# A change to a kernel

A Trainium2 kernel in raw Bass. Each change is traced through the code before it is run; then its result is given, and at the end why.

## The inputs

From the reference program:

~~~python
kernel_name = 'mk_gnn_preln_d4_gnn_r16_1c521f'
~~~

The reference program's inputs, by name, type and shape:

~~~text
x: float32 [3125, 256]
src: int32 [103125]
dst: int32 [103125]
edge_attr_18: float32 [103125, 18]
edge_attr_64: float32 [103125, 64]
edge_type_8: int32 [103125]
edge_weight: float32 [103125]
L0_gnn_Wqkv: float32 [256, 512]
L0_gnn_bqkv: float32 [512]
L0_gnn_Wk_rpe: float32 [18, 128]
L0_gnn_bk_rpe: float32 [128]
L0_gnn_Wq_rpe: float32 [18, 128]
L0_gnn_bq_rpe: float32 [128]
L1_gnn_Wq: float32 [256, 256]
L1_gnn_bq: float32 [256]
L1_gnn_Wk: float32 [256, 256]
L1_gnn_bk: float32 [256]
L1_gnn_Wv: float32 [256, 256]
L1_gnn_bv: float32 [256]
L1_gnn_We: float32 [64, 32]
L1_gnn_be: float32 [32]
L1_gnn_Wo: float32 [256, 256]
L1_gnn_bo: float32 [256]
L1_gnn_ln1_g: float32 [256]
L1_gnn_ln1_b: float32 [256]
L1_gnn_ln2_g: float32 [256]
L1_gnn_ln2_b: float32 [256]
L1_gnn_W1: float32 [256, 1024]
L1_gnn_b1: float32 [1024]
L1_gnn_W2: float32 [1024, 256]
L1_gnn_b2: float32 [256]
L1_gnn_alpha: float32 [1]
L1_gnn_beta: float32 [1]
L2_gnn_weight: float32 [8, 256, 256]
L2_gnn_gamma: float32 [256]
L2_gnn_beta: float32 [256]
L3_gnn_W: float32 [256, 256]
L3_gnn_attn_l: float32 [4, 64]
L3_gnn_attn_r: float32 [4, 64]
L3_gnn_bias: float32 [256]
~~~

## The kernel

This version passes the check below. Parts that the changes do not touch are left out, as marked.

~~~python
from contextlib import ExitStack, contextmanager
import concourse.bass as bass
from concourse import mybir
F32 = mybir.dt.float32
BF16 = mybir.dt.bfloat16
I32 = mybir.dt.int32
ALU = mybir.AluOpType
ACT = mybir.ActivationFunctionType
AX_X = mybir.AxisListType.X
P = 128
N, DIM, E = 3125, 256, 103125
BN = P - 2
NB = -(-N // BN)
NR = NB * BN
LAST = N - (NB - 1) * BN
# ... lines 16 to 20 left out
T = 856
STEPS = T // G
PAIRS = G // 2
# ... lines 24 to 34 left out
GROUP = 5
# ... lines 36 to 58 left out
            def sem(name):
                s = nc.alloc_semaphore(f"{label}_{name}")
                sems.append(s)
                return s
# ... lines 63 to 72 left out
def build_constants(nc, C):
    with phase(nc, "const") as ph:
        pool_step = ph.sem("pool_step")
        with ph.block() as block:
            @block.gpsimd
            def _(pool):
# ... lines 79 to 103 left out
                for i in range(2):
                    link(pool.memset(C.columns[:, 1, BN + i:BN + i + 1], float(BN + 1 - i)))
# ... lines 106 to 116 left out
def sort_all(nc, C, A, x, by_src, by_dst, projected, kv0, q0):
# ... lines 118 to 140 left out
    def fill_blank(eng, order):
        eng.dma_start(order.rec[0:EP].rearrange("(s p c) w -> p s (c w)", p=P, c=G),
                      order.blank[:].rearrange("p c w -> p (c w)").unsqueeze(1).to_broadcast([P, STEPS, G * order.width])
# ... lines 144 to 148 left out
    with phase(nc, "sort") as ph:
# ... lines 150 to 176 left out
        duo_hi = ph.sbuf("duo_hi", [1, STEPS])
        duo_lo = ph.sbuf("duo_lo", [1, STEPS])
# ... lines 179 to 219 left out
        with ph.block() as block:
# ... lines 221 to 251 left out
            def _(dve):
# ... lines 253 to 255 left out
                for i, K in enumerate(keys_of):
# ... lines 257 to 259 left out
                    link(dve, dve.scalar_tensor_tensor(out=lo_i[:], in0=hi_i[:], scalar=-float(BN), in1=K.key[:], op0=ALU.mult, op1=ALU.add))
# ... lines 261 to 278 left out
        def position_ones(dve, K, hi_out, lo_out, cols, ready):
            for out, digit, size in ((hi_out, K.hi_b, NB), (lo_out, K.lo_b, P)):
                dve.tensor_tensor(out, iota_twice[:, 0:size, :].unsqueeze(1).to_broadcast([P, HALF, size, 2]),
                                  digit[:, cols].rearrange("p (m i) -> p m i", i=2).unsqueeze(2).to_broadcast([P, HALF, size, 2]),
                                  ALU.is_equal).then_inc(ready, 1)
        def lay_out(dve, O, counts, done):
# ... lines 285 to 300 left out
            duo = duo_at[:].rearrange("o (s m) -> o m s", m=PAIRS)
# ... lines 302 to 310 left out
        with ph.block() as block:
# ... lines 312 to 341 left out
            def _(sp):
                full = (NB - 1) * BN
                sp.wait_ge(x_cleared, 2)
                sp.dma_start(x[0:BN, 0:NB - 1, :], A["x"][0:full].rearrange("(b p) w -> p b w", p=BN)).then_inc(x_in, 16)
# ... lines 346 to 367 left out
        def scatter(K, attr_dram, words, beside):
# ... lines 369 to 388 left out
            with ph.block() as block:
# ... lines 390 to 407 left out
                def _(pool):
                    pool.wait_ge(O.blanked, 16)
                    def body(j, b, ahead, tail):
                        pool.wait_ge(words_ready, at(j, b)(1, 1))
                        pool.wait_ge(attrs_in[b // 2], j * 16 + (32 if tail else 16))
                        for d in range(PAIRS):
                            pool.wait_ge(pos_ready, at(j, b)(PAIRS, d + 1))
# ... lines 415 to 422 left out
                def _(act):
# ... lines 424 to 444 left out
                    def body(j, b, ahead, tail):
                        n = at(j, b)
                        for d in range(PAIRS):
                            act.wait_ge(table_moved, n(PAIRS, d + 1))
                            act.wait_ge(looked_up, n(G, 2 * d))
                            act.copy(table[0:NB, (d + 1) % 2, :], ps[0:NB, TABLE, 0:P]).then_inc(table_ready, 1)
                            if ahead and d == 0:
                                if not opening(j, b, 1):
                                    act.wait_ge(pos_ready, n(PAIRS, 0))
# ... lines 454 to 462 left out
                def _(dve):
# ... lines 464 to 474 left out
                    def body(j, b, ahead, tail):
                        n, u = at(j, b), b % 2
                        for h in range(2):
                            dve.wait_ge(keys_ready, n(2, h + 1))
                            for c in range(4 * h, 4 * h + 4):
                                first, mates = (0, P) if c % 2 else (1, 0)
                                end = P * (c % 4) + P
                                last = dve.scalar_tensor_tensor(out=junk[:, c, 0:P + mates].rearrange("p (t e) -> p t e", e=P),
                                                                in0=ps[:, 4 + h, end - P - mates:end].rearrange("p (t e) -> p t e", e=P),
                                                                scalar=key_cur[:, u, c:c + 1], in1=earlier[:, first:2, :],
# ... lines 485 to 499 left out
                def _(pe):
# ... lines 501 to 512 left out
                    def keys(j, b, h, first=False):
                        pe.wait_ge(seg_ready, at(j, b)(1, 1))
                        if not first:
# ... lines 516 to 524 left out
                    def body(j, b, ahead, tail):
                        n, u = at(j, b), b % 2
                        pe.wait_ge(turned_copied, n(2, 2))
                        for d in range(PAIRS):
                            pe.wait_ge(table_ready, n(PAIRS, d + 1))
# ... lines 530 to 545 left out
                    pe.wait_ge(table_ready, PAIRS * ISTEPS + 1)
# ... lines 547 to 668 left out
        class SecondPass:
            @staticmethod
            def store(sp, j):
                sp.wait_ge(qkv_staged, j * 2 + 2)
                sp.sem_inc(stores_begun, 1)
                sp.dma_start(kv0[bass.ds(j * BN, BN), :], kv_row[0:BN, :]).then_inc(kv_stored, 16)
# ... lines 675 to 759 left out
            @block.sync
            def _(sp):
                with nc.allow_non_contiguous_dma(reason="one word per tile"):
                    for i, K in enumerate(keys_of):
                        O = K.order
                        seg_word = O.rec[0:EP].rearrange("(t q) w -> q t w", q=P)[:, :, O.words["seg"]]
                        whole = (TB - 1) * P
                        sp.dma_start(K.seg_head[:, 0:TB - 1], seg_word[0, 0:whole].rearrange("(k p) -> p k", p=P)).then_inc(head_in[i], 16)
                        sp.dma_start(K.seg_head[0:TLAST, TB - 1:TB], seg_word[0, whole:T].rearrange("(t o) -> t o", o=1)).then_inc(head_in[i], 16)
                        sp.dma_start(K.seg_prev[1:P, 0:1], seg_word[P - 1, 0:P - 1].rearrange("(t o) -> t o", o=1)).then_inc(head_in[i], 16)
                        sp.dma_start(K.seg_prev[:, 1:TB - 1], seg_word[P - 1, P - 1:whole - 1].rearrange("(k p) -> p k", p=P)).then_inc(head_in[i], 16)
                        sp.dma_start(K.seg_prev[0:TLAST, TB - 1:TB], seg_word[P - 1, whole - 1:T - 1].rearrange("(t o) -> t o", o=1)).then_inc(head_in[i], 16)
            @block.vector
            def _(dve):
                for i, K in enumerate(keys_of):
                    dve.wait_ge(head_in[i], 16 * 5)
                    dve.tensor_tensor(K.seg_prev[:], K.seg_prev[:], K.seg_head[:], ALU.is_equal).then_inc(cont_step, 1)
                    dve.wait_ge(cont_step, 2 * i + 1)
                    dve.tensor_tensor(K.order.cont_key[:], K.seg_prev[:], K.seg_head[:], ALU.mult).then_inc(cont_step, 1)
                for i, K in enumerate(keys_of):
                    dve.wait_ge(cont_rows, i + 1)
                    dve.tensor_copy(K.order.cont_all[:, 0:512], ps[:, 2 * i, :])
                    dve.tensor_copy(K.order.cont_all[:, 512:TB * P], ps[:, 2 * i + 1, 0:TB * P - 512])
            @block.tensor
            def _(pe):
                for i, K in enumerate(keys_of):
                    pe.wait_ge(cont_step, 2 * i + 2)
                    for k in range(TB):
                        last = pe.matmul(ps[:, 2 * i + k // 4, P * (k % 4):P * (k % 4) + P],
                                         K.order.cont_key[:, k:k + 1].to_broadcast([P, P]), C.ident[:], start=True, stop=True)
                    last.then_inc(cont_rows, 1)
class Consts:
    pass
def make_constants(nc, ctx):
    def sb(name, shape, dt=F32):
        return ctx.enter_context(nc.sbuf_tensor(name, shape, dt))
    C = Consts()
    C.psum = ctx.enter_context(nc.psum_tensor("banks", [P, 8, 512], F32))
    C.ident, C.ident_b = sb("ident", [P, P]), sb("ident_b", [P, P], BF16)
    C.lower, C.upper = sb("lower", [P, P]), sb("upper", [P, P])
    C.ones, C.to_next = sb("ones", [P, P]), sb("to_next", [P, P])
    C.zeros_b = sb("zeros_b", [P, P], BF16)
    C.iota, C.iota_i, C.iota_b = sb("iota", [P, P]), sb("iota_i", [P, P], I32), sb("iota_b", [P, P], BF16)
    C.columns, C.minus_p = sb("columns", [P, 2, P]), sb("minus_p", [P, 1])
    C.far_blank = sb("far_blank", [P, DIM + 2 * MOST_HEADS])
    C.far_blanked = nc.alloc_semaphore("far_blanked")
    return C
def make_order(nc, ctx, label, attrs, width, **words):
    def sb(name, shape, dt=F32):
        return ctx.enter_context(nc.sbuf_tensor(f"{label}_{name}", shape, dt))
    O = Order(label, attrs, width, **words)
    O.rec = nc.dram_tensor(f"{label}_records", (EP, width), F32, kind="Internal").ap()
    O.has_edges = sb("has_edges", [P, NB])
    O.duo_block = sb("duo_block", [1, STEPS], I32)
    O.cont_key, O.cont_all = sb("cont_key", [P, TB]), sb("cont_all", [P, TB * P])
    O.blank = sb("blank", [P, G, width])
    O.blanked = nc.alloc_semaphore(f"{label}_blanked")
    return O
def blocks_of(eng, O, j, b, bufs):
    word = eng.value_load(O.duo_block[0:1, bass.ds(j * bufs + b, 1)])
    return [((word >> (5 * m)) & 31).with_bounds(min_val=0, max_val=NB - 1) for m in range(PAIRS)]
def edge_layer(nc, C, L, label, tab, q, acc, weights):
    kind, H, O, koff = L.kind, L.heads, L.order, L.koff
    MW, OW, ps = L.msg_width, L.out_width, C.psum
    word0 = 0 if kind < 3 else O.attrs
    RW = O.width - word0
    seg, lo, idx = (O.words[w] - word0 for w in ("seg", "lo", "idx"))
    HG = G * H
    dh = DIM // H
    QW = L.q_width
    DU = {0: 2, 1: PAIRS, 3: 1}[kind]
    HOT = F32 if kind < 3 else BF16
    BANKS = (1, 2, 5)
    HALF_BANKS = (1, 3)
    LO_BANKS = {0: (5, 5), 1: (3, 3), 3: (3, 2)}[kind]
    SEG_BANK = {1: 0, 3: 5}.get(kind)
    SCORE_AT = (0, 2 * P) if kind == 0 else (4, P)
    EXP_AT = 3 * P if kind == 0 else 2 * P
# ... lines 838 to 844 stand in the diff
        return lambda k, o: j * (UNROLL * k) + (b * k + o)
    def size(j):
        return FINAL if isinstance(j, int) and j == ROUNDS - 1 else UNROLL
    def first_steps(j, b, n):
        return isinstance(j, int) and j * UNROLL + b < n
    def before(j, b, lag):
        if b >= lag:
            return j, b - lag
        return None if isinstance(j, int) and j == 0 else (j - 1, UNROLL + b - lag)
    def after(j, b, lead):
        if b + lead < size(j):
            return j, b + lead
        return None if isinstance(j, int) and j == ROUNDS - 1 else (j + 1, b + lead - UNROLL)
    def turn_of(j, b):
        return j * (UNROLL // BUFS) + b // BUFS
    def steps(eng, body):
        for j in repeated(eng, ROUNDS - 1):
            for b in range(UNROLL):
                body(j, b)
        for b in range(FINAL):
            body(ROUNDS - 1, b)
    def drained(body):
        for b in range(FINAL, FINAL + 3):
            body(ROUNDS - 1, b)
    def lagging(j, b, lag):
        if b < size(j):
            return before(j, b, lag)
        return (j, b - lag) if b - lag < FINAL else None
    with phase(nc, label) as ph:
        rec = ph.sbuf("rec", [P, UNROLL, G, RW])
        reci = rec[:].bitcast(I32)
        kv = ph.sbuf("kv", [P, BUFS, G, koff + OW])
        hot = ph.sbuf("hot", [P, 2, G, P])
        hot_t = ph.sbuf("hot_t", [P, 2, G, P], HOT)
        apart = ph.sbuf("apart", [P, G, P], BF16)
        off = ph.sbuf("off", [P, G, P], BF16)
        lo_b = ph.sbuf("lo_b", [P, G], BF16)
        tied = ph.sbuf("tied", [P, G])
        column = ph.sbuf("column", [P, 2, G])
        seg_wide = ph.sbuf("seg_wide", [P, G, H])
        pen = ph.sbuf("pen", [HG, 3, P + 1])
        run_max = ph.sbuf("run_max", [HG, P])
        seg_max = ph.sbuf("seg_max", [HG, P])
        last_max = ph.sbuf("last_max", [HG, P])
        below = ph.sbuf("below", [HG, P])
        expo = ph.sbuf("expo", [HG, P])
        score = ph.sbuf("score", [P, G, H])
        score_raw = ph.sbuf("score_raw", [P, G, H])
        pair_sums = ph.sbuf("pair_sums", [P, HELD, PAIRS, OW])
        if kind == 0:
            K = G // 2 * O.width
            w_attr = ph.sbuf("w_attr", [K, 2, 2 * QW])
            attr_t = ph.sbuf("attr_t", [K, 2, 2, P])
        if kind == 3:
            q_left = ph.sbuf("q_left", [P, NB, H])
            q_parts = ph.sbuf("q_parts", [P, NB, 3, H], BF16)
            right = ph.sbuf("right", [P, G, H])
        cleared = ph.sem("cleared")
        weights_in = ph.sem("weights_in")
        rec_in = [ph.sem(f"rec_in{i}") for i in range(UNROLL // LOAD)]
        gathered = [[ph.sem(f"gathered{b}{h}") for h in range(2)] for b in range(BUFS)]
        gathers_begun = ph.sem("gathers_begun")
        cols_ready = ph.sem("cols_ready")
        lo_rows = ph.sem("lo_rows")
        lo_apart = ph.sem("lo_apart")
        hot_t_ready = ph.sem("hot_t_ready")
        front_turned = ph.sem("front_turned")
        front_copied = ph.sem("front_copied")
        seg_turned = ph.sem("seg_turned")
        attrs_copied = ph.sem("attrs_copied")
        at_edges = ph.sem("at_edges")
        edges_used = ph.sem("edges_used")
        score_done = ph.sem("score_done")
        score_turned = ph.sem("score_turned")
        below_done = ph.sem("below_done")
        max_kept = ph.sem("max_kept")
        exp_done = ph.sem("exp_done")
        exp_turned = ph.sem("exp_turned")
        tail_copied = ph.sem("tail_copied")
        turns_begun = ph.sem("turns_begun")
        placed = ph.sem("placed")
        off_ready = ph.sem("off_ready")
        hot_ready = ph.sem("hot_ready")
# ... lines 928 to 934 stand in the diff
        keyed = ph.sem("keyed")
        scanned = ph.sem("scanned")
        parts_ready = ph.sem("parts_ready")
        keyed_links = {0: 2, 1: 3, 3: 1}[kind]
        with ph.block() as block:
            @block.sync
            def _(sp):
                if kind == 0:
                    sp.wait_ge(cleared, 1)
                    for c in range(G // 2):
                        for i, (w, bias) in enumerate(weights):
                            r0 = c * O.width
                            cols = slice(i * QW, i * QW + QW)
                            sp.dma_start(w_attr[r0:r0 + O.attrs, c % 2, cols], w).then_inc(weights_in, 16)
                            r0 += O.words["one"]
                            sp.dma_start(w_attr[r0:r0 + 1, c % 2, cols], bias.rearrange("(o n) -> o n", o=1)).then_inc(weights_in, 16)
                records = O.rec.rearrange("(t p) w -> p t w", p=P)
                def body(j, b):
                    if b % LOAD:
                        return
                    some = min(LOAD, size(j) - b)
                    if not first_steps(j, b, UNROLL):
                        sp.wait_ge(score_done, at(j, b)(1, some) - UNROLL)
                    sp.dma_start(rec[:, b:b + some].rearrange("p s c w -> p (s c) w"),
                                 records[:, bass.ds(j * (UNROLL * G) + b * G, some * G), word0:O.width]).then_inc(rec_in[b // LOAD], 16)
                steps(sp, body)
            @block.gpsimd
            def _(pool):
                if kind == 0:
                    pool.memset(w_attr[:], 0.0).then_inc(cleared, 1)
                def body(j, b):
                    r = b % BUFS
                    pool.wait_ge(rec_in[b // LOAD], j * 16 + 16)
                    for c in range(G):
                        if c % 4 == 0:
                            if not first_steps(j, b, BUFS):
                                pool.wait_ge(summed, at(j, b)(PAIRS, c // 2 + 2) - BUFS * PAIRS)
                            pool.sem_inc(gathers_begun, 1)
                        pool.indirect_dma_start(kv[:, r, c, 0:koff + DIM], None, tab,
                                                bass.IndirectOffsetOnAxis(ap=reci[:, b, c, idx:idx + 1], axis=0)
                                                ).then_inc(gathered[r][c // 4], 16)
                steps(pool, body)
            @block.tensor
            def _(pe):
                if kind == 0:
                    pe.wait_ge(weights_in, 16 * 16)
                if kind == 3:
                    pe.wait_ge(parts_ready, 5)
                def spread_lo(j, b, h):
                    n = at(j, b)
                    if h == 0:
                        pe.wait_ge(cols_ready, n(1, 1))
                    if kind < 3:
                        pe.wait_ge(lo_apart, n(2, h))
                    elif not first_steps(j, b, 1):
                        pe.wait_ge(lo_apart, n(2, h) - 1)
                    for c in range(4):
                        last = pe.matmul(ps[:, LO_BANKS[h], P * c:P * c + P], lo_b[:, 4 * h + c:4 * h + c + 1].to_broadcast([P, P]),
                                         C.ident_b[:], start=True, stop=True)
                    last.then_inc(lo_rows, 1)
                def front(j, b):
                    n = at(j, b)
                    spread_lo(j, b, 0)
                    if kind == 3:
                        spread_lo(j, b, 1)
                    if kind == 0:
                        pe.wait_ge(attrs_copied, n(1, 0))
                        if not first_steps(j, b, 3):
                            pe.wait_ge(below_done, n(1, 1) - 3)
                            pe.wait_ge(tail_copied, n(1, 1) - 3)
                        for u in range(2):
                            last = pe.transpose(ps[0:K, 0, P * u:P * u + P],
                                                rec[:, b, 4 * u:4 * u + 4, :].rearrange("p c w -> p (c w)"), C.ident[:])
                        last.then_inc(front_turned, 1)
                        return
                    pe.wait_ge(front_copied, n(1, 0))
                    if kind == 1 and not first_steps(j, b, 3):
                        pe.wait_ge(tail_copied, n(1, 1) - 3)
                    pe.matmul(ps[0:HG, SEG_BANK, 0:P], seg_wide[:].rearrange("p g h -> p (g h)"), C.to_next[:],
                              start=True, stop=True).then_inc(front_turned, 1)
                def turn_seg(j, b):
                    n = at(j, b)
                    pe.wait_ge(front_copied, n(1, 0))
                    if not first_steps(j, b, 4):
                        pe.wait_ge(sums_copied, n(PAIRS, 1) - 3 * PAIRS)
                    pe.matmul(ps[0:HG, 6, OW:OW + P], seg_wide[:].rearrange("p g h -> p (g h)"), C.to_next[:],
                              start=True, stop=True).then_inc(seg_turned, 1)
                def expand_half(j, b, h):
                    n = at(j, b)
                    blocks = blocks_of(pe, O, j, b, UNROLL)
                    first = HALF_BANKS[h]
                    if not first_steps(j, b, 1):
                        pe.wait_ge(edges_used, n(2, h) - 1)
                    pe.wait_ge(attrs_copied, n(1, 1))
                    for i in range(2):
                        mine = slice(K // 2 * i, K // 2 * i + K // 2)
                        pe.matmul(ps[:, first + i, :], attr_t[mine, b % 2, h, :], w_attr[mine].rearrange("k c w -> k (c w)"),
                                  start=True, stop=False, skip_group_check=True)
                    pe.wait_ge(hot_t_ready, n(2, h + 1))
                    for i in range(2):
                        rows = q[:, bass.ds(blocks[2 * h + i], 1), :].rearrange("p o w -> p (o w)")
                        for c in range(2):
                            last = pe.matmul(ps[:, first + i, 2 * QW * c + QW:2 * QW * c + 2 * QW], hot_t[:, b % 2, 4 * h + 2 * i + c, :], rows,
                                             start=False, stop=(c == 1), skip_group_check=True)
                    last.then_inc(at_edges, 1)
                def expand(j, b, pairs):
                    n = at(j, b)
                    blocks = blocks_of(pe, O, j, b, UNROLL)
# ... lines 1043 to 1050 left out
                    for m in pairs:
                        bank = BANKS[(PAIRS * b + m) % 3]
                        out = ps[:, bank, :].rearrange("p (c w) -> p c w", c=2)
                        rows = q[:, bass.ds(blocks[m], 1), :].rearrange("p o w -> p (o w)")
                        if not (isinstance(j, int) and j == 0 and PAIRS * b + m < 3):
                            pe.wait_ge(edges_used, n(PAIRS, m) - 2)
# ... lines 1057 to 1061 left out
                def turn_scores(j, b):
# ... lines 1063 to 1067 left out
                    if not first_steps(j, b, 1):
# ... lines 1069 to 1074 left out
                def turn_back(j, b):
# ... lines 1076 to 1081 left out
                    if not first_steps(j, b, 1):
                        pe.wait_ge(tail_copied, n(1, 0))
                    if kind == 0 and not first_steps(j, b, 1):
                        pe.wait_ge(sums_copied, n(PAIRS, 2) - PAIRS)
# ... lines 1086 to 1089 left out
                def sums(j, b, h):
# ... lines 1091 to 1095 left out
                    for m in (2 * h, 2 * h + 1):
# ... lines 1097 to 1100 left out
                        if not (first_steps(j, b, 1) and m < 2):
                            pe.wait_ge(sums_copied, n(PAIRS, m) - 1)
# ... lines 1103 to 1107 left out
                def with_past(j, b, m):
                    n = at(j, b)
                    block = blocks_of(pe, O, j, b, UNROLL)[m]
                    if not (first_steps(j, b, 1) and m == 0):
                        pe.wait_ge(acc_kept, n(PAIRS, m))
                    pe.matmul(ps[:, 6 + m % 2, 0:OW], C.ident[0:BN, :],
                              acc[0:BN, bass.ds(block, 1), :].rearrange("p o w -> p (o w)"), start=False, stop=True).then_inc(summed, 1)
# ... lines 1115 to 1124 left out
                def body(j, b):
                    inside = b < size(j)
# ... lines 1127 to 1156 left out
                def body_by_halves(j, b):
                    inside = b < size(j)
# ... lines 1159 to 1177 left out
                def body_by_heads(j, b):
                    inside = b < size(j)
# ... lines 1180 to 1182 left out
                        turn_scores(*older)
                    if oldest:
                        sums(*oldest, 0)
                    if ahead:
                        expand(*ahead, None)
                    if beyond:
                        front(*beyond)
                    if older:
                        if oldest:
                            pe.wait_ge(msg_done, at(*oldest)(2, 2))
                        turn_back(*older)
                    if oldest:
                        sums(*oldest, 1)
                if kind == 0:
                    body = body_by_halves
                if kind == 3:
                    body = body_by_heads
                steps(pe, body)
                drained(body)
            @block.scalar
            def _(act):
                ends_rows = C.ends[0:T, 0:OW].rearrange("(i q) w -> q i w", q=2)
                def columns(j, b):
                    act.wait_ge(rec_in[b // LOAD], j * 16 + 16)
                    act.copy(lo_b[:], rec[:, b, :, lo])
                    act.copy(seg_wide[:], rec[:, b, :, seg:seg + 1].to_broadcast([P, G, H])).then_inc(cols_ready, 1)
                def part(j, b, h):
                    act.wait_ge(lo_rows, at(j, b)(2, h + 1))
                    act.activation(apart[:, 4 * h:4 * h + 4, :], ps[:, LO_BANKS[h], :].rearrange("p (c e) -> p c e", c=4), ACT.Abs,
                                   bias=C.minus_p[:]).then_inc(lo_apart, 1)
                def hot_rows(j, b, h):
                    n = at(j, b)
                    if not first_steps(j, b, 2):
                        act.wait_ge(at_edges, n(DU, 0) - DU)
                    act.wait_ge(lo_apart, n(2, h + 1))
                    act.activation(hot_t[:, b % 2, 4 * h:4 * h + 4, :], apart[:, 4 * h:4 * h + 4, :], ACT.Relu, bias=1.0, scale=-1.0
                                   ).then_inc(hot_t_ready, 1)
                def front(j, b):
                    n = at(j, b)
                    act.wait_ge(front_turned, n(1, 1))
                    if kind == 0:
                        if not first_steps(j, b, 2):
                            act.wait_ge(at_edges, n(DU, 0) - DU)
                        act.copy(attr_t[:, b % 2], ps[0:K, 0, 0:2 * P].rearrange("k (h e) -> k h e", h=2)).then_inc(attrs_copied, 1)
                        return
                    if not first_steps(j, b, 3):
                        act.wait_ge(max_kept, n(1, 0) - 2)
                    act.mul(pen[:, b % 3, 1:P], ps[0:HG, SEG_BANK, 1:P], BIG).then_inc(front_copied, 1)
                def penalties(j, b):
                    n = at(j, b)
                    act.wait_ge(seg_turned, n(1, 1))
                    if not first_steps(j, b, 3):
                        act.wait_ge(max_kept, n(1, 0) - 2)
                    act.mul(pen[:, b % 3, 1:P], ps[0:HG, 6, OW + 1:OW + P], BIG).then_inc(front_copied, 1)
                def one_hot(j, b, between=None):
                    n = at(j, b)
                    act.wait_ge(placed, n(2, 2))
                    for c in range(G):
                        last = act.activation(off[:, c, :], C.columns[:, c % 2, :], ACT.Abs, bias=column[:, b % 2, c:c + 1], scale=-1.0)
                    last.then_inc(off_ready, 1)
                    if between:
                        move_sums(*between, (2,))
                    if not first_steps(j, b, 2):
                        act.wait_ge(summed, n(PAIRS, 0) - PAIRS)
                    act.wait_ge(off_ready, n(1, 1))
                    act.activation(hot[:, b % 2], off[:], ACT.Relu, bias=1.0, scale=-1.0).then_inc(hot_ready, 1)
                def exponentials(j, b):
                    act.wait_ge(below_done, at(j, b)(1, 1))
                    act.activation(expo[:], below[:], ACT.Exp).then_inc(exp_done, 1)
                def tails(j, b):
                    act.wait_ge(exp_turned, at(j, b)(1, 1))
                    if kind == 0:
                        r = b % BUFS
                        act.copy(kv[:, r, :, koff + DIM:koff + MW], ps[:, 0, EXP_AT:EXP_AT + HG].rearrange("p (c h) -> p c h", c=G))
                        act.copy(kv[:, r, :, koff + MW:koff + OW], ps[:, 7, OW:OW + HG].rearrange("p (c h) -> p c h", c=G)
                                 ).then_inc(tail_copied, 1)
                        return
                    act.copy(kv[:, b % BUFS, :, koff + DIM:koff + OW].rearrange("p c (i h) -> p i c h", i=2),
# ... lines 1261 to 1268 stand in the diff
                        if kind == 1:
                            act.copy(acc[:, bass.ds(blocks[m], 1), :].rearrange("p o w -> p (o w)"), ps[:, 6 + m % 2, 0:OW]
                                     ).then_inc(acc_kept, 1)
                            act.copy(pair_sums[ENDS:P, b % HELD, m, :], ps[ENDS:P, 6 + m % 2, 0:OW]).then_inc(sums_copied, 1)
                            continue
# ... lines 1274 to 1284 stand in the diff
                    part(0, 0, h)
                front(0, 0)
                if kind == 0:
                    penalties(0, 0)
                for h in range(2):
                    hot_rows(0, 0, h)
                columns(0, 1)
                def body(j, b):
                    inside = b < size(j)
                    older, oldest = lagging(j, b, 1), lagging(j, b, 2)
                    ahead, beyond = (after(j, b, 1), after(j, b, 2)) if inside else (None, None)
                    if ahead:
                        part(*ahead, 0)
                        if kind == 3:
                            part(*ahead, 1)
                        front(*ahead)
                        hot_rows(*ahead, 0)
                        if kind == 3:
                            hot_rows(*ahead, 1)
                    if older:
                        exponentials(*older)
                    if oldest:
                        move_sums(*oldest, (0, 1))
                    if ahead and kind < 3:
                        part(*ahead, 1)
                        if kind == 0:
                            penalties(*ahead)
                        hot_rows(*ahead, 1)
                    if beyond:
                        columns(*beyond)
                    if older and kind < 3:
                        tails(*older)
                    if older:
                        one_hot(*older, oldest if kind == 1 else None)
                    elif oldest and kind == 1:
                        move_sums(*oldest, (2,))
                    if older and kind == 3:
                        tails(*older)
                    if oldest:
# ... lines 1324 to 1330 stand in the diff
                dve.memset(pen[:], -BIG).then_inc(dve_set, 1)
                dve.wait_ge(dve_set, 2)
                if kind == 3:
                    made = [0]
                    def split(ins):
                        made[0] += 1
                        ins.then_inc(parts_ready, 1)
                        dve.wait_ge(parts_ready, made[0])
                    split(dve.tensor_copy(q_parts[:, :, 0, :], q[:]))
                    split(dve.tensor_tensor(q_left[:], q[:], q_parts[:, :, 0, :], ALU.subtract))
                    split(dve.tensor_copy(q_parts[:, :, 1, :], q_left[:]))
                    split(dve.tensor_tensor(q_left[:], q_left[:], q_parts[:, :, 1, :], ALU.subtract))
                    split(dve.tensor_copy(q_parts[:, :, 2, :], q_left[:]))
                def tie(j, b):
                    n = at(j, b)
                    dve.tensor_tensor(tied[:], rec[:, b, :, seg], O.cont_all[:, bass.ds(n(G, 0), G)], ALU.is_equal).then_inc(placed, 1)
                def place(j, b):
                    n = at(j, b)
                    if not first_steps(j, b, 2):
                        dve.wait_ge(off_ready, n(1, 0) - 1)
                    dve.wait_ge(placed, n(2, 1))
                    dve.scalar_tensor_tensor(out=column[:, b % 2, :], in0=tied[:], scalar=float(BN), in1=rec[:, b, :, lo],
                                             op0=ALU.mult, op1=ALU.max).then_inc(placed, 1)
                def scan(j, b, beside):
                    n = at(j, b)
                    behind = pen[:, b % 3]
                    dve.wait_ge(score_turned, n(1, 1))
                    dve.wait_ge(front_copied, n(1, 1))
                    bank, c0 = SCORE_AT
                    sc_t = ps[0:HG, bank, c0:c0 + P]
                    dve.tensor_tensor_scan(run_max[:], behind[:, 0:P], sc_t, -BIG, ALU.add, ALU.max).then_inc(scanned, 1)
                    if beside:
                        tie(*beside)
                    dve.wait_ge(scanned, n(2, 1))
                    dve.tensor_tensor_scan(seg_max[:, ::-1], behind[:, 1:P + 1][:, ::-1], run_max[:, ::-1], -BIG,
                                           ALU.add, ALU.max).then_inc(scanned, 1)
                    if beside:
                        place(*beside)
                    dve.wait_ge(scanned, n(2, 2))
                    dve.wait_ge(exp_turned, n(1, 0))
                    dve.tensor_tensor(below[:], sc_t, seg_max[:], ALU.subtract).then_inc(below_done, 1)
                    dve.scalar_tensor_tensor(out=last_max[:], in0=behind[:, 1:P + 1], scalar=0.0, in1=seg_max[:],
                                             op0=ALU.is_lt, op1=ALU.mult).then_inc(max_kept, 1)
                def add_sums(j, b, blocks, m):
                    n = at(j, b)
                    dve.wait_ge(sums_copied, n(PAIRS, m + 1))
                    if not (first_steps(j, b, 1) and m == 0):
                        dve.wait_ge(added, n(PAIRS, m))
                    rows = acc[:, bass.ds(blocks[m], 1), :].rearrange("p o w -> p (o w)")
                    dve.tensor_tensor(rows, pair_sums[:, b % HELD, m, :], rows, ALU.add).then_inc(added, 1)
                def weigh(j, b, h):
                    if h == 0:
                        dve.wait_ge(tail_copied, at(j, b)(1, 1))
                    t, r = slice(4 * h, 4 * h + 4), b % BUFS
                    v4 = kv[:, r, t, koff:koff + DIM].rearrange("p c (h d) -> p c h d", h=H)
                    exps = kv[:, r, t, koff + DIM:koff + MW]
                    if kind == 3:
                        exps = ps[:, 0, 2 * P:2 * P + HG].rearrange("p (c h) -> p c h", h=H)[:, t]
                    dve.tensor_tensor(v4, v4, bc(exps, dh), ALU.mult).then_inc(msg_done, 1)
                def bank_of(b, m):
                    return ps[:, BANKS[(PAIRS * b + m) % 3], :].rearrange("p (c w) -> p c w", c=2)
                def half_of(h):
                    first = HALF_BANKS[h]
                    return ps[:, first:first + 2, :].rearrange("p k (c w) -> p (k c) w", c=2)
                def key_half(j, b, h):
                    n, r = at(j, b), b % BUFS
                    if kind == 3 and h == 0:
                        dve.wait_ge(at_edges, n(1, 1))
                        dve.tensor_reduce(right[:], ps[:, 1, 0:3 * HG].rearrange("p (g i h) -> p g h i", g=G, i=3), AX_X, ALU.add
                                          ).then_inc(edges_used, 1)
                    dve.wait_ge(gathered[r][h], turn_of(j, b) * 64 + 64)
                    if kind == 0:
                        k4 = kv[:, r, 4 * h:4 * h + 4, 0:QW]
                        dve.wait_ge(at_edges, n(2, h + 1))
                        dve.tensor_tensor(k4, half_of(h)[:, :, 0:QW], k4, ALU.add).then_inc(keyed, 1)
                    if kind == 1:
                        t = slice(4 * h, 4 * h + 4)
                        k4 = kv[:, r, t, 0:QW].rearrange("p c (h d) -> p c h d", h=H)
                        ep = rec[:, b, t, 0:dh].unsqueeze(2).to_broadcast([P, 4, H, dh])
                        dve.tensor_tensor(k4, k4, ep, ALU.add).then_inc(keyed, 1)
                def multiply_half(j, b, h):
# ... lines 1412 to 1417 left out
                    for m in (2 * h, 2 * h + 1):
                        k2 = kv[:, r, 2 * m:2 * m + 2, 0:QW]
                        dve.wait_ge(at_edges, n(PAIRS, m + 1))
# ... lines 1421 to 1448 left out
                def body(j, b):
                    inside = b < size(j)
# ... lines 1451 to 1457 left out
                    blocks = blocks_of(dve, O, *gone, UNROLL) if gone else None
# ... lines 1459 to 1489 left out
def relation_sums(nc, C, O, label, tab, acc):
# ... lines 1491 to 1494 left out
    BUFS = BUFS2
    UNROLL = 2 * BUFS
# ... lines 1497 to 1499 left out
    ROUNDS = -(-STEPS // UNROLL)
    FINAL = STEPS - (ROUNDS - 1) * UNROLL
    def at(j, b):
        return lambda k, o: j * (UNROLL * k) + (b * k + o)
    def opening(j, b, n):
        return isinstance(j, int) and j * UNROLL + b < n
    def turn_of(j, b):
        return j * (UNROLL // BUFS) + b // BUFS
    def steps(eng, body):
        for j in repeated(eng, ROUNDS - 1):
            for b in range(UNROLL):
                body(j, b, (j, b + 1) if b < UNROLL - 1 else (j + 1, 0))
# ... lines 1512 to 1515 left out
    with phase(nc, label) as ph:
        rec = ph.sbuf("rec", [P, UNROLL, G, RW])
# ... lines 1518 to 1521 left out
        rec_in = [ph.sem(f"rec_in{i}") for i in range(UNROLL // LOAD)]
# ... lines 1523 to 1527 left out
        with ph.block() as block:
            @block.sync
            def _(sp):
                records = O.rec.rearrange("(t p) w -> p t w", p=P)
                def body(j, b, ahead):
                    if b % LOAD:
                        return
                    some = min(LOAD, (FINAL if isinstance(j, int) and j == ROUNDS - 1 else UNROLL) - b)
                    if not opening(j, b, UNROLL):
                        sp.wait_ge(step_summed, at(j, b)(1, some) - UNROLL)
                    sp.dma_start(rec[:, b:b + some].rearrange("p s c w -> p (s c) w"),
                                 records[:, bass.ds(j * (UNROLL * G) + b * G, some * G), word0:O.width]).then_inc(rec_in[b // LOAD], 16)
# ... lines 1540 to 1554 left out
            def _(pe):
                def body(j, b, ahead):
                    n = at(j, b)
                    if not opening(j, b, SETS):
                        pe.wait_ge(added, n(PAIRS, 0) - (SETS - 1) * PAIRS)
                    pe.wait_ge(hot_ready, n(1, 1))
                    for m in range(PAIRS):
# ... lines 1562 to 1569 left out
            def _(dve):
# ... lines 1571 to 1582 left out
                def body(j, b, ahead):
                    n = at(j, b)
                    beyond = None
                    if ahead:
                        beyond = (ahead[0], ahead[1] + 1) if ahead[1] < UNROLL - 1 else (ahead[0] + 1, 0)
                        if isinstance(beyond[0], int) and beyond[0] * UNROLL + beyond[1] >= STEPS:
# ... lines 1589 to 1591 left out
                    blocks = blocks_of(dve, O, j, b, UNROLL)
                    dve.wait_ge(step_summed, n(1, 1))
                    for m in range(PAIRS):
                        if not (opening(j, b, 1) and m == 0):
                            dve.wait_ge(added, n(PAIRS, m))
# ... lines 1597 to 1599 left out
class Parts:
    def __init__(self, ph, L, far_dram):
        H, OW = L.heads, L.out_width
# ... lines 1603 to 1667 left out
def load_parts(sp, S):
    sp.wait_ge(S.far_out, 16 * TB)
    sp.wait_ge(S.far_cleared, 1)
    for g in range(GROUPS):
        rows = S.far_dram[GROUP * g * BN:GROUP * (g + 1) * BN, :]
        sp.dma_start(S.far[0:BN, group_of(g), :], rows.rearrange("(b p) w -> p b w", p=BN)).then_inc(S.far_in, 16)
# ... lines 1674 to 1742 left out
def split_parts(nc, C, L, ph, S, beside=Alone):
    H, O, MW, OW, ps = L.heads, L.order, L.msg_width, L.out_width, C.psum
    dh = DIM // H
    with ph.block() as block:
# ... lines 1747 to 1783 left out
        def _(dve):
# ... lines 1785 to 1793 left out
            for i in range(TB):
                first = same_column(i, i)
                dve.tensor_scalar(S.same[:, first:first + TB - i, :].rearrange("p k e -> p (k e)"), O.cont_all[:, P * i:TB * P],
# ... lines 1797 to 1848 left out
def join_and_project(nc, C, L, label, far_dram, home, x, tables, x_kept, h_kept, ln, weights, key_bias, q_scale, heads):
# ... lines 1850 to 1853 left out
    with phase(nc, label) as ph:
# ... lines 1855 to 1927 left out
        with ph.block() as block:
# ... lines 1929 to 1939 left out
            def _(sp):
                for b in range(NB):
                    sp.wait_ge(staged, b + 1)
                    sp.dma_start(tables[b * BN:b * BN + BN, :], stage[0:BN, b % 3, :]).then_inc(stored[b % 3], 16)
# ... lines 1944 to 2055 left out
def join_and_forward(nc, C, L, label, far_dram, home, x, rel, x_kept, h_kept, out_w, out_b, alpha_dram, ln, w1, b1, w2, b2, beta_dram, rel_w):
# ... lines 2057 to 2066 left out
    with phase(nc, label) as ph:
# ... lines 2068 to 2146 left out
        with ph.block() as block:
# ... lines 2148 to 2170 left out
            def _(sp):
# ... lines 2172 to 2174 left out
                for g in range(GROUPS):
# ... lines 2176 to 2179 left out
                    for b in members(g):
                        for c in range(CHUNKS):
                            n = CHUNKS * b + c
                            sp.wait_ge(staged, n + 1)
                            sp.dma_start(rel[b * BN:b * BN + BN, CHUNK * c:CHUNK * c + CHUNK], stage[0:BN, n % SLOTS, :]).then_inc(stored[n % SLOTS], 16)
# ... lines 2185 to 2187 left out
            def _(pe):
# ... lines 2189 to 2247 left out
                for stage_name, g in stages_of_forward():
                    first, last_block = GROUP * g, GROUP * g + GROUP - 1
                    if stage_name == "out":
# ... lines 2251 to 2254 left out
                        t = turn_out(first)
# ... lines 2256 to 2260 left out
                    elif stage_name == "forward":
                        if g == 0:
                            pe.wait_ge(weights_scaled, 6)
                        t = turn_forward(first)
                        ahead = turn_forward(first + 1)
                        banks_free()
                        hide(first, t)
# ... lines 2268 to 2273 left out
                    elif stage_name == "tables":
                        if g == 0:
                            pe.wait_ge(relations_in, 16 * R)
                        t = turn_tables(first)
# ... lines 2278 to 2283 left out
            def _(act):
# ... lines 2285 to 2316 left out
                for stage_name, g in stages_of_forward():
                    first, last_block = GROUP * g, GROUP * g + GROUP - 1
                    if stage_name == "out":
                        for b in members(g):
                            copy_turned(out_done, b + 1)
                        if g:
                            norm_x(first - GROUP)
                            norm_x(first - GROUP + 1)
                        if g < 3:
                            roots(act, M1, g)
                    elif stage_name == "forward":
                        if g == 0:
                            act.wait_ge(bias_ready, 1)
                            norm_y(first)
                            norm_y(first + 1)
                        copy_turned(hidden_mult, 2 * first + 2)
                        copy_turned(hidden_mult, 2 * first + 4)
                        norm_y(first + 2)
# ... lines 2335 to 2341 left out
                        if g == GROUPS - 1:
                            norm_x(first)
                            norm_x(first + 1)
                    elif stage_name == "tables":
                        copy_turned(chunk_done, CHUNKS * first + CHUNKS)
                        for b in members(g):
# ... lines 2348 to 2352 left out
                            if b == first and 3 <= g + 1 < GROUPS:
                                roots(act, M1, g + 1)
                            if b == first + 1 and g + 1 < GROUPS:
# ... lines 2356 to 2383 left out
def batch_norm_and_tables(nc, C, label, agg, x, right, feat, gamma_dram, beta_dram, w_dram, att_l_dram, att_r_dram):
# ... lines 2385 to 2389 left out
    with phase(nc, label) as ph:
# ... lines 2391 to 2434 left out
        with ph.block() as block:
# ... lines 2436 to 2445 left out
            def _(sp):
# ... lines 2447 to 2452 left out
                for b in range(NB):
                    sp.wait_ge(staged, b + 1)
                    sp.dma_start(feat[b * BN:b * BN + BN, :], stage[0:BN, b % 3, 0:H + DIM]).then_inc(stored[b % 3], 16)
# ... lines 2456 to 2458 left out
            def _(pe):
                pe.wait_ge(masked, 1)
                for b in range(NB):
                    last = pe.matmul(ps[:, SUM, 0:DIM], C.ones[0:BN, :], agg[0:BN, b, :], start=(b == 0), stop=(b == NB - 1))
                last.then_inc(summed, 1)
                for g in range(GROUPS):
                    pe.wait_ge(squared, g + 1)
                    for b in members(g):
                        last = pe.matmul(ps[:, SQUARES, 0:DIM], C.ones[0:BN, :], square[0:BN, b, :], start=(b == 0), stop=(b == NB - 1))
# ... lines 2468 to 2590 left out
def combine(nc, C, L, label, far_dram, home, target, bias_dram, out):
    O = L.order
    with phase(nc, label) as ph:
# ... lines 2594 to 2611 left out
        with ph.block() as block:
            @block.sync
            def _(sp):
                for g in range(GROUPS):
                    b0, blocks = g * GROUP, GROUP - (g == GROUPS - 1)
                    sp.wait_ge(x_added, 4 * g + 4)
                    sp.dma_start(out[b0 * BN:(b0 + blocks) * BN].rearrange("(b p) w -> p b w", p=BN), target[0:BN, b0:b0 + blocks, :]
                                 ).then_inc(stored, 16)
                sp.dma_start(out[(NB - 1) * BN:N], target[0:LAST, NB - 1, :]).then_inc(stored, 16)
# ... lines 2621 to 2700 left out
~~~

## The check

Each version is built for the chip and then run in the instruction-level simulator with its race detector on. The run must end, and the outputs must be finite and agree with the reference within bounds. A version can fail by a data race, a semaphore race, a deadlock, NaN or inf, wrong values, a read of memory that it has not written, or a refusal by the build. The simulator fills memory that was never written with NaN and refuses most reads of bytes that still belong to an earlier tile.

## Change 1, to the kernel above

~~~diff
--- before.py
+++ after.py
@@ -838,7 +838,7 @@
     UNROLL = 12
     LOAD = 4
     ENDS = 96
-    HELD = 4
+    HELD, STORED = 4, 2
     ROUNDS = -(-STEPS // UNROLL)
     FINAL = STEPS - (ROUNDS - 1) * UNROLL
     def at(j, b):
@@ -928,7 +928,7 @@
         msg_done = ph.sem("msg_done")
         summed = ph.sem("summed")
         sums_copied = ph.sem("sums_copied")
-        ends_out = ph.sem("ends_out")
+        ends_out = [ph.sem(f"ends_out{i}") for i in range(2)]
         added = ph.sem("added")
         acc_kept = ph.sem("acc_kept")
         dve_set = ph.sem("dve_set")
@@ -1261,8 +1261,8 @@
                              ps[:, 0, 2 * P:2 * P + 2 * HG].rearrange("p (i c h) -> p i c h", i=2, c=G)).then_inc(tail_copied, 1)
                 def move_sums(j, b, pairs):
                     n = at(j, b)
-                    if 0 in pairs and b % HELD == 0:
-                        act.wait_ge(ends_out, j * (UNROLL // HELD * 16) + b // HELD * 16)
+                    if 0 in pairs and b % STORED == 0 and not first_steps(j, b, HELD):
+                        act.wait_ge(ends_out[b // STORED % 2], (j * (UNROLL // HELD) + b // HELD) * 16)
                     blocks = blocks_of(act, O, j, b, UNROLL) if kind == 1 else None
                     for m in pairs:
                         act.wait_ge(summed, n(PAIRS, m + 1))
@@ -1274,11 +1274,12 @@
                         if not first_steps(j, b, 1):
                             act.wait_ge(added, n(PAIRS, m) - (PAIRS - 1))
                         act.copy(pair_sums[:, b % HELD, m, :], ps[:, 6 + m % 2, 0:OW]).then_inc(sums_copied, 1)
-                    if PAIRS - 1 in pairs and (b % HELD == HELD - 1 or b == size(j) - 1):
-                        held = b % HELD + 1
+                    if PAIRS - 1 in pairs and (b % STORED == STORED - 1 or b == size(j) - 1):
+                        held = b % STORED + 1
+                        first = b % HELD + 1 - held
                         act.wait_ge(sums_copied, n(PAIRS, PAIRS))
                         act.dma_start(ends_rows[:, bass.ds(at(j, b + 1 - held)(PAIRS, 0), held * PAIRS), :],
-                                      pair_sums[BN:P, 0:held].rearrange("p s m w -> p (s m) w")).then_inc(ends_out, 16)
+                                      pair_sums[BN:P, first:first + held].rearrange("p s m w -> p (s m) w")).then_inc(ends_out[b // STORED % 2], 16)
                 act.wait_ge(dve_set, 2)
                 columns(0, 0)
                 for h in range(2):
@@ -1324,7 +1325,8 @@
                         move_sums(*oldest, (3,) if kind == 1 else (2, 3))
                 steps(act, body)
                 drained(body)
-                act.wait_ge(ends_out, -(-STEPS // HELD) * 16)
+                for i in range(2):
+                    act.wait_ge(ends_out[i], -(-(STEPS - STORED * i) // HELD) * 16)
             @block.vector
             def _(dve):
                 dve.memset(acc[:], 0.0).then_inc(dve_set, 1)
~~~

### Trace

**Step 1. Inventory of the diff.**
- Hunk 1 keeps `HELD` at 4 and adds `STORED = 2`. The `pair_sums` shape `[P, HELD, PAIRS, OW]` stays.
- Hunk 2 makes `ends_out` a list of two semaphores.
- Hunk 3 changes the wait before `pair_sums` slots are rewritten: every second step, on `ends_out[b // STORED % 2]`, skipped in the first four steps.
- Hunk 4 changes the store of partitions 126 and 127 to `ends_rows`: two steps per DMA, source slots `first:first + held`, increment on one of the two semaphores.
- Hunk 5 waits at the end for both semaphores.

**Step 2. Constants.** `STEPS = T // G`. The slices `4 * h:4 * h + 4` with h in 0, 1 give G = 8, so PAIRS = 4 and STEPS = 107. With UNROLL 12, ROUNDS = 9 and FINAL = 107 - 96 = 11. UNROLL is a multiple of both 2 and 4, so the slot `b % HELD` and the semaphore index `b // 2 % 2` continue evenly over round borders: b = 10, 11 use slots 2, 3 and semaphore 1, and the next round's b = 0 uses slot 0 and semaphore 0.

**Step 3. Which slots and rows does each store cover?**
- b = 1: held = 1 % 2 + 1 = 2, first = 1 + 1 - 2 = 0. Slots 0:2, rows from `at(j, 0)(4, 0)`, eight of them, semaphore 0.
- b = 3: first = 3 + 1 - 2 = 2, slots 2:4, rows from step 2, semaphore 1.
- b = 5: slots 0:2, semaphore 0. b = 7: slots 2:4, semaphore 1. b = 9: semaphore 0. b = 11: 11 % 4 = 3, first = 2, semaphore 1.
- Last round, b = 10 = size - 1: held = 10 % 2 + 1 = 1, first = 2 + 1 - 1 = 2, slot 2:3. Step 106 was copied to slot 10 % 4 = 2. Rows start at 8 * 48 + 40 = 424, four of them, ending at 428. `ends_rows` has T / 2 = 428 positions on its `i` axis, so the end is exact.

Source and destination counts agree: 2 partitions by held * 4 by OW. Each step is stored once.

**Step 4. Is the slot reuse still guarded?** The copy at step n writes slot n % 4, last read by the store covering step n - 4. The wait value is `(j * 3 + b // 4) * 16`.
- j = 0, b = 0 and 2: skipped, since slots 0 to 3 have no earlier store.
- j = 0, b = 4: `ends_out[0]` ≥ 16, which is the store issued after step 1. Slots 0 and 1 are then free for steps 4 and 5.
- j = 0, b = 6: `ends_out[1]` ≥ 16, the store after step 3.
- j = 0, b = 10: `ends_out[1]` ≥ 32, the stores after steps 3 and 7.
- j = 1, b = 0: `ends_out[0]` ≥ 48, the stores at b = 1, 5, 9.
- j = 1, b = 2: `ends_out[1]` ≥ 48, the stores at b = 3, 7, 11.
- j = 8, b = 10: `ends_out[1]` ≥ (24 + 2) * 16 = 416. Stores so far on it: 24, then b = 3 and 7, which makes 26.

No value exceeds what has been issued, and each includes the store that read the slots. The wait sits ahead of the copies in the same ACT stream, under `0 in pairs`, and every kind calls `move_sums(*oldest, (0, 1))` first. The odd step of a pair is covered by the even step's wait.

**Step 5. Can two stores in flight satisfy one wait together?** The Trainium skill's DMA page warns that two DMAs in flight on one semaphore can fill each other's count. Here two stores can now be in flight, for instance those after steps 1 and 3. They count on different semaphores. The next store on semaphore 0 is issued at step 5, and step 4 has already waited for 16 on it. At step 7 the same holds for semaphore 1 through step 6. Each semaphore carries at most one open store, so each wait identifies its increments uniquely.

**Step 6. Do the stores see finished copies?** Just before the DMA stands `act.wait_ge(sums_copied, n(PAIRS, PAIRS))`, which is 4n + 4. Every copy increments `sums_copied` on completion, in kind 1 through the `pair_sums[ENDS:P, ...]` copy and in the others through the full copy. ACT is a strict FIFO, so that count covers step n - 1 as well. For kind 1 the copy covers partitions 96 to 127 and the DMA reads 126 and 127: written bytes only.

**Step 7. Can the copy now overtake the DVE reader?** In kinds other than 1, `add_sums` reads `pair_sums[:, b % HELD, m, :]`. The copy at (n, m) waits for `added` ≥ 4n + m - 3. The read of the old slot made `added` reach 4(n - 4) + m + 1, a smaller number. This wait is independent of `ends_out`, so the relaxed store wait exposes nothing.

**Step 8. Register values and borders.** In the repeated rounds, for b = 0 the oldest step is `(j - 1, 10)`. It now takes a wait with `((j - 1) * 3 + 2) * 16` on semaphore 1; formerly only multiples of four waited. The same kind of expression, sum times constant, appears in `turn_of(j, b) * 64 + 64`. `first_steps` tests `isinstance(j, int)`, so a register round always waits. Were its value zero, the wait at b = 0 would be for 0 and harmless. `repeated` itself is left out.

In the drain, b = 11 gives step 9, b = 12 gives step 10 and b = 13 gives None. Step 10 therefore makes the last short store, once.

**Step 9. The final waits.** i = 0: -(-107 // 4) = 27, so 432. i = 1: -(-105 // 4) = 27, so 432. Issued on semaphore 0: 8 * 3 plus b = 1, 5, 9 makes 27. On semaphore 1: 24 plus b = 3, 7, 10 makes 27. Neither wait hangs, and neither leaves a store open when the phase ends.

**Step 10. Names, resources, engine.** `ph.sem` appends each new semaphore to the phase's list, so both are treated like the rest. One more semaphore against the 256 on the core, of which some are reserved, is small. `first` is a local of `move_sums`, and nothing later in it reads another `first`. The source is SBUF with partitions in dim 0, step one row, followed by contiguous words; two partitions starting at 126 are what the earlier DMA used too, and the alignment rule concerns element size only. The destination rows are disjoint between stores, so two open stores need no mutual order. On `ends_out` ACT waits only on DMAs it has issued itself, so no new cycle between engines arises. No other printed line uses `ends_out`.

**Step 11. Weighing.** No fault was found. The riskiest new accesses are the copies into slots 0 and 1 at steps 4 and 5 while the store of slots 2 and 3 is still running. They are closed by `act.wait_ge(ends_out[b // STORED % 2], (j * (UNROLL // HELD) + b // HELD) * 16)`, whose count is exact in the first, middle and last rounds. What remains is the unseen `repeated` and the lowering of the expression. The forecast is that the version will pass.

Verdict before the run: it passes the check (chance of passing: 95 in 100).

### Result

The version passed the check. It also gave the right result on a Trainium2 chip.

## Why change 1 passed

A near version failed with a semaphore race:

~~~text
SemaphoreRace: Activation (I-52755) waits for semaphore $141 edges0_ends_out >= 16, which can be met by Activation (I-52644) (incremented it to 16) and also by Activation (I-52742) (incremented it to 32): on hardware the wait may pass after either.
~~~

From that version to this one:

~~~diff
--- before.py
+++ after.py
@@ -929,5 +929,5 @@
         summed = ph.sem("summed")
         sums_copied = ph.sem("sums_copied")
-        ends_out = ph.sem("ends_out")
+        ends_out = [ph.sem(f"ends_out{i}") for i in range(2)]
         added = ph.sem("added")
         acc_kept = ph.sem("acc_kept")
@@ -1263,5 +1263,5 @@
                     n = at(j, b)
                     if 0 in pairs and b % STORED == 0 and not first_steps(j, b, HELD):
-                        act.wait_ge(ends_out, (j * (UNROLL // STORED) + b // STORED - 1) * 16)
+                        act.wait_ge(ends_out[b // STORED % 2], (j * (UNROLL // HELD) + b // HELD) * 16)
                     blocks = blocks_of(act, O, j, b, UNROLL) if kind == 1 else None
                     for m in pairs:
@@ -1280,5 +1280,5 @@
                         act.wait_ge(sums_copied, n(PAIRS, PAIRS))
                         act.dma_start(ends_rows[:, bass.ds(at(j, b + 1 - held)(PAIRS, 0), held * PAIRS), :],
-                                      pair_sums[BN:P, first:first + held].rearrange("p s m w -> p (s m) w")).then_inc(ends_out, 16)
+                                      pair_sums[BN:P, first:first + held].rearrange("p s m w -> p (s m) w")).then_inc(ends_out[b // STORED % 2], 16)
                 act.wait_ge(dve_set, 2)
                 columns(0, 0)
@@ -1326,5 +1326,6 @@
                 steps(act, body)
                 drained(body)
-                act.wait_ge(ends_out, -(-STEPS // STORED) * 16)
+                for i in range(2):
+                    act.wait_ge(ends_out[i], -(-(STEPS - STORED * i) // HELD) * 16)
             @block.vector
             def _(dve):
~~~

Stores now leave after every second step, and the wait at step 4 lets the store of slots 2 and 3 stay in flight while slots 0 and 1 are rewritten. That is where it could break.

In the near version both stores counted on one `ends_out`. The wait at step 4 was `(0 * 6 + 2 - 1) * 16` = 16. By then the store after step 1 and the store after step 3 had both been issued. The message reports this: `>= 16` can be met by I-52644 (to 16) and also by I-52742 (to 32). That these are the stores after steps 1 and 3, and I-52755 the wait at step 4, is likely from the value, since the message prints no step.

The rule comes from the message and from the Trainium skill's DMA page: a DMA's increments arrive separately from its engines, so two DMAs in flight on one semaphore can fill each other's count.

Here `.then_inc(ends_out[b // STORED % 2], 16)` sends the two stores to different semaphores, and `(j * (UNROLL // HELD) + b // HELD) * 16` waits for every store already issued on the chosen one. Step 4 thus waits for 16 on semaphore 0, which only the store after step 1 has incremented. Step 5 issues the next store there afterwards. The final waits want 27 stores each, 432, and 27 are issued on each. What the near version would do on a chip is not run.

The trace in hindsight. The forecast was right. Step 5 decided it: it asked whether two stores in flight could meet one wait together, which is the near version's fault, and closed it with at most one open store per semaphore. Step 4 supplied the counts (16, 32, 48, 416) and step 9 the two final values of 432; all recount correctly. Step 8 rested on the left-out `repeated`. The pass settles that doubt for this build, together with the lowering of the wait expression.

To carry over. When a change lets a second DMA be in flight before the first is waited for, check that each wait that alone is to show a DMA landed has no open DMA on its semaphore that the wait does not count, unless that DMA's increments are ordered after the counted ones, and recount the waits per semaphore through the short last round.
